# A change to a kernel

A Trainium2 kernel in Tile for eight cores. Each change is traced through the code before it is run; then its result is given, and at the end why.

## The inputs

From the reference program:

~~~python
kernel_name = 'mk_xattn_ffn_d1_seqx_r4_ed9e60'
~~~

The reference program's inputs, by name, type and shape, before any split over the cores:

~~~text
x: bfloat16 [2, 1024, 256]
ctx_1024: bfloat16 [2, 154, 256]
L0_xattn_Wq: bfloat16 [16, 256, 16]
L0_xattn_bq: bfloat16 [16, 16]
L0_xattn_Wk: bfloat16 [16, 256, 16]
L0_xattn_bk: bfloat16 [16, 16]
L0_xattn_Wv: bfloat16 [16, 256, 16]
L0_xattn_bv: bfloat16 [16, 16]
L0_xattn_Wo: bfloat16 [256, 256]
L0_xattn_bo: bfloat16 [256]
L0_ffn_router_w: bfloat16 [8, 256]
L0_ffn_w1: bfloat16 [8, 1024, 256]
L0_ffn_w2: bfloat16 [8, 256, 1024]
~~~

## The kernel

This version passes the check below.

~~~python
from concourse import mybir
from concourse.libnrt import PhysicalAddress, get_dma_mask_from_physical, logical_to_physical_core_id
import concourse.bass as bass
BF = mybir.dt.bfloat16
F32 = mybir.dt.float32
F16 = mybir.dt.float16
ALU = mybir.AluOpType
ACTF = mybir.ActivationFunctionType
AX = mybir.AxisListType
ALL = ("core_a", "core_b", "hbm")
def input_shard_spec():
    return {
        "x": ("core_a", ("core_b", "hbm"), None),
        "ctx_1024": ("core_a", None, None),
        "L0_ffn_w1": (ALL, None, None),
        "L0_ffn_w2": (ALL, None, None),
    }
def kernel(tc, ins, outs):
    nc = tc.nc
    out = outs[0]
    x, ctx = ins["x"], ins["ctx_1024"]
    NCH = 4
    BLK = 64
    NOV = 7
    NB = 8 + NOV
    NCOL = NB * BLK
    PE, ACT, DVE, POOL = (mybir.EngineType.PE, mybir.EngineType.Activation, mybir.EngineType.DVE, mybir.EngineType.Pool)
    with (
        tc.sbuf_pool(name="sb", bufs=1) as sb,
        tc.sbuf_pool(name="wk", bufs=2) as wk,
    ):
        big_n = [0]
        big_cm, tr_cm = tc.psum_pool(name="pbig", bufs=2), tc.psum_pool(name="ptr", bufs=3)
        pbig = big_cm.__enter__()
        ptr = tr_cm.__enter__()
        wm_cm = tc.psum_pool(name="pwm", bufs=1)
        pwm = wm_cm.__enter__()
        def big():
            big_n[0] += 1
            return pbig.tile([128, 2, 512], F32, name=f"big{big_n[0]}", tag="big")
        def trp(shape, dt=BF):
            big_n[0] += 1
            return ptr.tile(list(shape), dt, name=f"tr{big_n[0]}", tag="tr")
        def small(name, shape=(128, 2, 8), dt=F32):
            return sb.tile(list(shape), dt, name=name)
        pid = nc.sync.partition_id()
        nc.scalar.preload_act_table_set("natural_log_exp_and_others")
        w12 = wk.tile([128, 2, 8, 256], BF, name="w12", tag="w12", bufs=1)
        w1n = w12[:, 0, :, :]
        w2n = w12[:, 1, :, :].rearrange("p (t a) d -> p t (a d)", t=2)
        xs = sb.tile([128, 2, 256], BF, name="xs")
        c0 = sb.tile([128, 256], BF, name="c0")
        c1 = sb.tile([32, 256], BF, name="c1")
        wqp = sb.tile([128, 16, 32], BF, name="wqp")
        wkp = sb.tile([128, 16, 32], BF, name="wkp")
        wvp = sb.tile([128, 16, 32], BF, name="wvp")
        wo = sb.tile([128, 2, 264], BF, name="wo")
        bq = sb.tile([1, 16, 32], BF, name="bq")
        bk = sb.tile([1, 16, 32], BF, name="bk")
        bv = sb.tile([1, 256], BF, name="bv")
        bo = sb.tile([1, 256], BF, name="bo")
        rwn = sb.tile([8, 256], BF, name="rwn")
        al = sb.tile([128, 2, 8, 256], BF, name="al")
        nc.vector.memset(bk[:, :, 16:32], 0.0)
        nc.vector.memset(bk[:, :, 16:17], 1.0)
        nc.vector.memset(bq[:, :, 16:32], 0.0)
        w1v = ins["L0_ffn_w1"][0, :, :].rearrange("(t p) d -> p t d", p=128)
        w2v = ins["L0_ffn_w2"][0, :, :].rearrange("(t p) h -> p t h", p=128)
        with nc.allow_non_contiguous_dma("weights are read per head"):
            nc.sync.dma_start(out=xs[:], in_=x[0, :, :].rearrange("(t p) d -> p t d", p=128))
            nc.scalar.dma_start(out=c0[:], in_=ctx[0, 0:128, :])
            nc.scalar.dma_start(out=c1[0:26, :], in_=ctx[0, 128:154, :])
            nc.sync.dma_start(out=wkp[:], in_=ins["L0_xattn_Wk"][:, :, :].rearrange("h (p j) k -> p h (j k)", j=2))
            nc.sync.dma_start(out=wqp[:], in_=ins["L0_xattn_Wq"][:, :, :].rearrange("h (p j) k -> p h (j k)", j=2))
            nc.scalar.dma_start(out=bk[:, :, 0:16], in_=ins["L0_xattn_bk"][:, :].unsqueeze(0))
            nc.scalar.dma_start(out=bq[:, :, 0:16], in_=ins["L0_xattn_bq"][:, :].unsqueeze(0))
            nc.scalar.dma_start(out=rwn[:], in_=ins["L0_ffn_router_w"][:, :])
            nc.scalar.dma_start(out=bv[:], in_=ins["L0_xattn_bv"][:, :].rearrange("h k -> (h k)").unsqueeze(0))
            nc.scalar.dma_start(out=bo[:], in_=ins["L0_xattn_bo"][:].unsqueeze(0))
            for hf in range(2):
                nc.sync.dma_start(out=w1n[:, 4 * hf:4 * hf + 4, :], in_=w1v[:, 4 * hf:4 * hf + 4, :])
                nc.sync.dma_start(out=w2n[:, :, 512 * hf:512 * hf + 512], in_=w2v[:, :, 512 * hf:512 * hf + 512])
                if hf == 0:
                    nc.sync.dma_start(out=wo[:, :, 0:256], in_=ins["L0_xattn_Wo"][:, :].rearrange("(t p) d -> p t d", p=128))
                    nc.sync.dma_start(out=wvp[:], in_=ins["L0_xattn_Wv"][:, :, :].rearrange("h (p j) k -> p h (j k)", j=2))
        send = sb.tile([128, NCH, 1024], BF, name="send")
        every = [sb.tile([128, 8, 1024], BF, name=f"every{q}") for q in range(NCH)]
        with (
            tc.collective(replica_groups=[list(range(8))], shared_outs=[e[:] for e in every] + [al[:]], sems=NCH + 2) as cc,
            tc.manual_schedule(engines={PE, ACT, DVE, POOL}),
        ):
            ident = sb.tile([128, 128], BF, name="ident")
            nc.gpsimd.memset(ident[:], 0.0)
            nc.gpsimd.affine_select(out=ident[:], in_=ident[:], compare_op=ALU.not_equal, fill=1.0,
                                    base=0, pattern=[[-1, 128]], channel_multiplier=1)
            ones = sb.tile([1, 256], BF, name="ones")
            nc.gpsimd.memset(ones[:], 1.0)
            eps = small("eps", (128, 1))
            nc.vector.memset(eps[:], 1e-5)
            wq = sb.tile([128, 2, 16, 32], BF, name="wq")
            wkk = sb.tile([128, 2, 16, 32], BF, name="wkk")
            nc.vector.memset(wkk[:, :, :, 16:32], 0.0)
            nc.vector.memset(wq[:, :, :, 16:32], 0.0)
            qT = [sb.tile([128, 256], BF, name=f"qT{g}") for g in range(4)]
            kT = [sb.tile([128, 160], BF, name=f"kT{g}") for g in range(4)]
            cT = sb.tile([128, 2, 160], BF, name="cT")
            nc.gpsimd.memset(cT[:, :, 154:160], 0.0)
            for g in range(4):
                nc.gpsimd.memset(kT[g][:, 154:160], 0.0)
            def dhalf(ap, dk):
                return ap.rearrange("p (i j) -> p j i", j=2)[:, dk, :]
            xn = sb.tile([128, 2, 256], BF, name="xn")
            st1, mv1 = small("st1", (128, 2, 6)), small("mv1", (128, 2, 2))
            lv1, rs1, sd1 = small("lv1", (128, 2)), small("rs1", (128, 2)), small("sd1", (128, 2))
            for t in range(2):
                nc.vector.bn_stats(st1[:, t, :], xs[:, t, :])
            for t in range(2):
                nc.vector.bn_aggr(mv1[:, t, :], st1[:, t, :])
            nc.scalar.activation(lv1[:], mv1[:, :, 1], ACTF.Ln, bias=eps[:])
            nc.scalar.activation(rs1[:], lv1[:], ACTF.Exp, scale=-0.5)
            for t in range(2):
                nc.vector.tensor_scalar(xn[:, t, :], xs[:, t, :], mv1[:, t, 0:1], rs1[:, t:t + 1], ALU.subtract, ALU.mult)
            pc = trp([128, 2, 160])
            for dk in range(2):
                nc.tensor.transpose(pc[:, dk, 0:128], dhalf(c0[:], dk), ident[:])
                nc.tensor.transpose(pc[:, dk, 128:154], dhalf(c1[0:26, :], dk), ident[0:26, 0:26])
            nc.scalar.copy(cT[:, :, 0:154], pc[:, :, 0:154])
            for j in range(2):
                nc.vector.tensor_copy(wkk[:, j, :, 0:16], wkp[:, :, 16 * j:16 * j + 16])
            xnT = sb.tile([128, 2, 256], BF, name="xnT")
            px = trp([128, 2, 256])
            for t in range(2):
                for dk in range(2):
                    nc.tensor.transpose(px[:, dk, t * 128:(t + 1) * 128], dhalf(xn[:, t, :], dk), ident[:])
            nc.scalar.copy(xnT[:], px[:])
            nc.scalar.activation(sd1[:], lv1[:], ACTF.Exp, scale=0.5)
            rwm, rwc = small("rwm", (8, 1)), sb.tile([8, 256], BF, name="rwc")
            for j in range(2):
                nc.vector.tensor_copy(wq[:, j, :, 0:16], wqp[:, :, 16 * j:16 * j + 16])
            pb = trp([128, 8], F32)
            for g in range(4):
                nc.tensor.matmul(pb[:, g:g + 1], bq[:, 4 * g:4 * g + 4, :].rearrange("p h k -> p (h k)"), ones[:, 0:1], start=True, stop=True)
                nc.tensor.matmul(pb[:, 4 + g:5 + g], bk[:, 4 * g:4 * g + 4, :].rearrange("p h k -> p (h k)"), ones[:, 0:1], start=True, stop=True)
            bqk = small("bqk", (128, 8))
            nc.vector.tensor_copy(bqk[:], pb[:])
            def project_k(gp):
                pk = trp([128, 2, 256], F32)
                for i in range(2):
                    g = 2 * gp + i
                    for dk in range(2):
                        nc.tensor.matmul(pk[:, i, 0:154], wkk[:, dk, 4 * g:4 * g + 4, :].rearrange("p h k -> p (h k)"), cT[:, dk, 0:154], start=(dk == 0), stop=(dk == 1))
                nc.vector.tensor_scalar(kT[2 * gp][:, 0:154], pk[:, 0, 0:154], bqk[:, 4 + 2 * gp:5 + 2 * gp], None, ALU.add)
                nc.scalar.activation(kT[2 * gp + 1][:, 0:154], pk[:, 1, 0:154], ACTF.Identity, bias=bqk[:, 5 + 2 * gp:6 + 2 * gp])
            def project_q(gp):
                pq = big()
                for i in range(2):
                    g = 2 * gp + i
                    for dk in range(2):
                        nc.tensor.matmul(pq[:, i, 0:256], wq[:, dk, 4 * g:4 * g + 4, :].rearrange("p h k -> p (h k)"), xnT[:, dk, :], start=(dk == 0), stop=(dk == 1))
                nc.vector.tensor_scalar(qT[2 * gp][:], pq[:, 0, 0:256], bqk[:, 2 * gp:2 * gp + 1], None, ALU.add)
                nc.scalar.activation(qT[2 * gp + 1][:], pq[:, 1, 0:256], ACTF.Identity, bias=bqk[:, 2 * gp + 1:2 * gp + 2])
            a0 = wk.tile([128, 4, 4, 256], BF, name="a0", tag="a0", bufs=1)
            a1 = sb.tile([128, 4, 256], BF, name="a1")
            def exp0(gp, jp):
                ps = big()
                for i in range(2):
                    for ji in range(2):
                        j, g = 2 * jp + ji, 2 * gp + i
                        nc.tensor.matmul(ps[:, ji, i * 256:(i + 1) * 256], kT[g][32 * j:32 * j + 32, 0:128], qT[g][32 * j:32 * j + 32, :], start=True, stop=True)
                nc.scalar.activation(a0[:, 2 * jp:2 * jp + 2, 2 * gp:2 * gp + 2, :].rearrange("p j g t -> p j (g t)"), ps[:], ACTF.Exp, scale=0.25)
            def exp1(jp):
                ps = big()
                for g in range(4):
                    for ji in range(2):
                        j = 2 * jp + ji
                        nc.tensor.matmul(ps[32 * g:32 * g + 32, ji, 0:256], kT[g][32 * j:32 * j + 32, 128:160], qT[g][32 * j:32 * j + 32, :], start=True, stop=True, tile_position=(32 * j, 32 * g))
                nc.scalar.activation(a1[:, 2 * jp:2 * jp + 2, :], ps[:, :, 0:256], ACTF.Exp, scale=0.25)
            def warm(n):
                pd = pwm.tile([128, 512], F32, name=f"pd{n}_{big_n[0]}", tag="pd")
                for _ in range(n):
                    nc.tensor.matmul(pd[:], ident[:], send[:, 0, 0:512], start=True, stop=True)
            def expert(q, evac):
                p = trp([128, 1024])
                for dk in range(2):
                    for i in range(2):
                        nc.tensor.transpose(p[:, dk * 256 + i * 128:dk * 256 + (i + 1) * 128], w1n[:, 2 * q + i, dk * 128:(dk + 1) * 128], ident[:])
                for i in range(2):
                    for dh in range(2):
                        nc.tensor.transpose(p[:, 512 + i * 256 + dh * 128:512 + i * 256 + (dh + 1) * 128], w2n[:, dh, (2 * q + i) * 128:(2 * q + i + 1) * 128], ident[:])
                evac(send[:, q, :], p[:])
                cc.remote_dma_broadcast_einops(every[q][:], send[:, q, :], remote_sem=cc.sems[q], repeat="R p f -> S p R f")
            onesm = sb.tile([128, 128], BF, name="onesm")
            upper = sb.tile([128, 128], BF, name="upper")
            v0 = sb.tile([128, 4, 4, 17], BF, name="v0")
            v1 = sb.tile([128, 4, 4, 17], BF, name="v1")
            nc.gpsimd.memset(onesm[:], 1.0)
            nc.gpsimd.affine_select(out=upper[:], in_=onesm[:], compare_op=ALU.is_gt, fill=0.0,
                                    base=0, pattern=[[1, 128]], channel_multiplier=-1)
            def iota(name, shape, pattern, base, dt=F32):
                tl = sb.tile(list(shape), dt, name=name)
                nc.gpsimd.iota(tl[:], pattern=pattern, base=base, channel_multiplier=0, allow_small_or_imprecise_dtypes=True)
                return tl
            io = iota("io", [128, NCOL], [[1, NCOL]], 0, F16)
            io8 = iota("io8", [128, 8], [[1, 8]], 0)
            thr2 = iota("thr2", [128, 8], [[BLK, 8]], BLK)
            thr3 = iota("thr3", [128, 3], [[BLK, 3]], BLK)
            cadd = iota("cadd", [128, 8], [[-BLK, 8]], 8 * BLK - BLK)
            e64 = iota("e64", [1, 8], [[BLK, 8]], 0, BF)
            iov = iota("iov", [1, NOV], [[1, NOV]], 0)
            pw8 = small("pw8", (1, NOV))
            for v in range(NOV):
                nc.gpsimd.memset(pw8[:, v:v + 1], float(8 ** v))
            ones8 = small("ones8", (128, 8))
            nc.gpsimd.memset(ones8[:], 1.0)
            incl9 = small("incl9", (128, 9))
            nc.gpsimd.memset(incl9[:], 0.0)
            nc.gpsimd.memset(v0[:, :, :, 16:17], 1.0)
            nc.gpsimd.memset(v1[:], 0.0)
            for g in range(4):
                nc.gpsimd.memset(v1[32 * g:32 * g + 26, :, g, 16:17], 1.0)
            project_k(0)
            project_q(0)
            project_k(1)
            project_q(1)
            nc.vector.tensor_reduce(rwm[:], rwn[:], AX.X, ALU.add)
            nc.vector.tensor_scalar(rwm[:], rwm[:], 1.0 / 256, None, ALU.mult)
            nc.vector.tensor_scalar(rwc[:], rwn[:], rwm[:], None, ALU.subtract)
            exp0(0, 0)
            rw = sb.tile([128, 2, 8], BF, name="rw")
            prw = trp([128, 2, 8])
            for dk in range(2):
                nc.tensor.transpose(prw[:, dk, :], dhalf(rwc[:], dk), ident[0:8, 0:8])
            nc.vector.tensor_copy(rw[:], prw[:])
            woT = sb.tile([128, 2, 256], BF, name="woT")
            pw = trp([128, 2, 256])
            for dk in range(2):
                for i in range(2):
                    nc.tensor.transpose(pw[:, dk, i * 128:(i + 1) * 128], dhalf(wo[:, i, 0:256], dk), ident[:])
            nc.vector.tensor_copy(woT[:], pw[:])
            exp0(0, 1)
            pbc = trp([128, 4], F32)
            for dk in range(2):
                nc.tensor.matmul(pbc[:, dk:dk + 1], bv[:, dk * 128:(dk + 1) * 128], ones[:, 0:1], start=True, stop=True)
                nc.tensor.matmul(pbc[:, 2 + dk:3 + dk], dhalf(bo[:], dk), ones[:, 0:1], start=True, stop=True)
            bcol = small("bcol", (128, 4))
            nc.vector.tensor_copy(bcol[:], pbc[:])
            pwr = trp([128, 2, 8], F32)
            for i in range(2):
                for dk in range(2):
                    nc.tensor.matmul(pwr[:, i, :], woT[:, dk, i * 128:(i + 1) * 128], rw[:, dk, :], start=(dk == 0), stop=(dk == 1))
            nc.vector.tensor_copy(wo[:, :, 256:264], pwr[:])
            expert(0, nc.vector.tensor_copy)
            exp0(1, 0)
            exp0(1, 1)
            bvb = sb.tile([128, 4, 128], BF, name="bvb")
            nc.gpsimd.tensor_copy(bvb[:], bcol[:].unsqueeze(2).to_broadcast([128, 4, 128]))
            pv = trp([128, 512], F32)
            for dk in range(2):
                nc.tensor.matmul(pv[:, 0:256].rearrange("p (h k) -> p h k", h=16), cT[:, dk, 0:128], wvp[:, :, 16 * dk:16 * dk + 16], start=(dk == 0), stop=(dk == 1))
            pv1 = trp([128, 512], F32)
            for g in range(4):
                for dk in range(2):
                    nc.tensor.matmul(pv1[32 * g:32 * g + 32, 0:64].rearrange("p (h k) -> p h k", h=4), cT[:, dk, 128:160], wvp[:, 4 * g:4 * g + 4, 16 * dk:16 * dk + 16], start=(dk == 0), stop=(dk == 1))
            nc.vector.tensor_copy(v0[:, :, :, 0:16], pv[:, 0:256].rearrange("p (g j k) -> p j g k", g=4, j=4))
            for g in range(4):
                nc.vector.tensor_copy(v1[32 * g:32 * g + 26, :, g, 0:16], pv1[32 * g:32 * g + 26, 0:64].rearrange("p (j k) -> p j k", j=4))
            exp1(0)
            pbo = trp([128, 512], F32)
            nc.tensor.matmul(pbo[:, 0:264], bvb[:, 0, :], wo[:, 0, :], start=True, stop=False, skip_group_check=True)
            nc.tensor.matmul(pbo[:, 0:264], bvb[:, 1, :], wo[:, 1, :], start=False, stop=False, skip_group_check=True)
            for dk in range(2):
                nc.tensor.matmul(pbo[:, 256:264], bvb[:, 2 + dk, :], rw[:, dk, :], start=False, stop=False, skip_group_check=True)
            nc.tensor.matmul(pbo[:, 0:256], ones[:, 0:128], bo[:], start=False, stop=True, skip_group_check=True)
            for t in range(2):
                for dk in range(2):
                    nc.tensor.matmul(pbo[:, 272 + t * 8:280 + t * 8], xnT[:, dk, t * 128:(t + 1) * 128], rw[:, dk, :], start=False, stop=(dk == 1), skip_group_check=True)
            exp1(1)
            xb = small("xb", (128, 2, 256))
            xl, blr = small("xl"), small("blr", (128, 8))
            nc.vector.tensor_tensor(xb[:], xs[:], pbo[:, 0:256].unsqueeze(1).to_broadcast([128, 2, 256]), ALU.add)
            nc.vector.tensor_copy(blr[:], pbo[:, 256:264])
            for t in range(2):
                nc.vector.scalar_tensor_tensor(xl[:, t, :], pbo[:, 272 + t * 8:280 + t * 8], sd1[:, t:t + 1], blr[:], ALU.mult, ALU.add)
            expert(1, nc.vector.tensor_copy)
            x2 = small("x2", (128, 2, 256))
            sx = small("sx", (128, 2))
            lg = small("lg")
            den = small("den", (128, 2, 16))
            on = sb.tile([128, 2, 256], BF, name="on")
            onT = sb.tile([128, 2, 256], BF, name="onT")
            def attend(check):
                po = big()
                for t in range(2):
                    pov = po[:, t, 0:272].rearrange("p (j g k) -> p j g k", j=4, g=4)
                    first = True
                    for j in range(4):
                        for g in range(4):
                            nc.tensor.matmul(pov[:, j, g, :], a0[:, j, g, t * 128:(t + 1) * 128], v0[:, j, g, :], start=first, stop=False, skip_group_check=True)
                            first = False
                    for j in range(4):
                        nc.tensor.matmul(pov[:, j, :, :].rearrange("p g k -> p (g k)"), a1[:, j, t * 128:(t + 1) * 128], v1[:, j, :, :].rearrange("p g k -> p (g k)"), start=False, stop=(j == 3), skip_group_check=True)
                rec = wk.tile([128, 2, 16], F32, name="rec", tag="rec")
                dv = po[:, :, 0:272].rearrange("p t (h k) -> p t h k", k=17)[:, :, :, 16]
                nc.vector.reciprocal(rec[:], dv)
                for t in range(2):
                    pov = po[:, t, 0:272].rearrange("p (j g k) -> p j g k", j=4, g=4)
                    nc.vector.tensor_tensor(on[:, t, :].rearrange("p (g j k) -> p j g k", g=4, j=4), pov[:, :, :, 0:16], rec[:, t, :].rearrange("p (j g) -> p j g", j=4).unsqueeze(3).to_broadcast([128, 4, 4, 16]), ALU.mult)
                    if check and t == 1:
                        nc.vector.tensor_scalar(den[:], dv, 1e-25, 1e25, ALU.max, ALU.min)
                        ok = sb.tile([128, 2, 16], BF, name="ok")
                        nc.vector.tensor_tensor(ok[:], den[:], dv, ALU.is_equal)
                    pt = trp([128, 2, 128])
                    for dk in range(2):
                        nc.tensor.transpose(pt[:, dk, :], on[:, t, dk * 128:(dk + 1) * 128], ident[:])
                    if t == 0:
                        nc.scalar.copy(onT[:, :, t * 128:(t + 1) * 128], pt[:])
                    else:
                        nc.vector.tensor_copy(onT[:, :, t * 128:(t + 1) * 128], pt[:])
                ret = None
                if check:
                    pk_ = trp([1, 32], F32)
                    nc.tensor.matmul(pk_[:], onesm[:, 0:1], ok[:].rearrange("p t h -> p (t h)"), start=True, stop=True)
                    okn = sb.tile([1, 1], mybir.dt.int32, name="okn")
                    with nc.allow_low_precision("a count below 2**24"):
                        nc.vector.tensor_reduce(okn[:], pk_[:], AX.X, ALU.add)
                    ret = nc.values_load(okn[0:1, 0:1], engines=(PE, ACT, DVE, POOL),
                                         min_val=0, max_val=4096, skip_runtime_bounds_check_because="a count of 4096 comparisons")
                pp = big()
                for t in range(2):
                    for dk in range(2):
                        nc.tensor.matmul(pp[:, t, 0:264], onT[:, dk, t * 128:(t + 1) * 128], wo[:, dk, :], start=(dk == 0), stop=(dk == 1))
                nc.vector.tensor_tensor(lg[:], pp[:, :, 256:264], xl[:], ALU.add)
                for t in range(2):
                    nc.vector.scalar_tensor_tensor(x2[:, t, :], pp[:, t, 0:256], 1.0, xb[:, t, :], ALU.mult, ALU.add, accum_out=sx[:, t:t + 1])
                return ret
            nok = attend(True)
            expert(2, nc.scalar.copy)
            with tc.If(nok < 4096):
                mpad = sb.tile([128, 2, 4, 4, 32], BF, name="mpad")
                nc.gpsimd.memset(mpad[:], 0.0)
                for t in range(2):
                    for j in range(4):
                        ps = big()
                        for g in range(4):
                            nc.tensor.matmul(ps[:, g // 2, (g % 2) * 154:(g % 2) * 154 + 154], qT[g][32 * j:32 * j + 32, t * 128:(t + 1) * 128], kT[g][32 * j:32 * j + 32, 0:154], start=True, stop=True)
                        for h in range(2):
                            nc.vector.tensor_reduce(mpad[:, t, 2 * h:2 * h + 2, j, 16], ps[:, h, 0:308].rearrange("p (i c) -> p i c", i=2), AX.X, ALU.max, negate=True)
                for g in range(4):
                    pm = trp([128, 256])
                    for t in range(2):
                        nc.tensor.transpose(pm[:, t * 128:(t + 1) * 128], mpad[:, t, g, :, :].rearrange("p j k -> p (j k)"), ident[:])
                    nc.vector.tensor_add(qT[g][:], qT[g][:], pm[:])
                for gp in range(2):
                    for jp in range(2):
                        exp0(gp, jp)
                for jp in range(2):
                    exp1(jp)
                attend(False)
            xn2 = sb.tile([128, 2, 256], BF, name="xn2")
            junk = sb.tile([128, 256], BF, name="junk")
            nm, sq, lv2, rs2, nb = (small(n, (128, 2)) for n in ("nm", "sq", "lv2", "rs2", "nb"))
            nc.scalar.mul(nm[:], sx[:], -1.0 / 256)
            for t in range(2):
                nc.scalar.activation(junk[:], x2[:, t, :], ACTF.Square, bias=nm[:, t:t + 1], accum_out=sq[:, t:t + 1])
            nc.scalar.activation(lv2[:], sq[:], ACTF.Ln, bias=eps[:], scale=1.0 / 256)
            nc.scalar.activation(rs2[:], lv2[:], ACTF.Exp, scale=-0.5)
            for t in range(2):
                nc.scalar.mul(nb[:, t:t + 1], nm[:, t:t + 1], rs2[:, t:t + 1])
                nc.scalar.activation(xn2[:, t, :], x2[:, t, :], ACTF.Identity, bias=nb[:, t:t + 1], scale=rs2[:, t:t + 1])
            warm(1)
            mx, mi = small("mx"), small("mi", dt=mybir.dt.uint32)
            for t in range(2):
                nc.vector.max(mx[:, t, :], lg[:, t, :])
            for t in range(2):
                nc.vector.max_index(mi[:, t, :], mx[:, t, :], lg[:, t, :])
            oh = small("oh", (128, 2, 2, 8))
            nc.vector.tensor_tensor(oh[:], io8[:].unsqueeze(1).unsqueeze(1).to_broadcast([128, 2, 2, 8]), mi[:, :, 0:2].unsqueeze(3).to_broadcast([128, 2, 2, 8]), ALU.is_equal)
            mask = small("mask", dt=BF)
            nc.vector.tensor_tensor(mask[:], oh[:, :, 0, :], oh[:, :, 1, :], ALU.add)
            pr = trp([128, 3, 8], F32)
            nc.tensor.matmul(pr[:, 0, :], ones[:, 0:128], e64[:], start=True, stop=False, skip_group_check=True)
            nc.tensor.matmul(pr[:, 1, :], ones[:, 0:128], e64[:], start=False, stop=False, skip_group_check=True)
            nc.tensor.matmul(pr[:, 2, :], onesm[:], mask[:, 0, :], start=False, stop=False, skip_group_check=True)
            nc.tensor.matmul(pr[:, 2, :], onesm[:], mask[:, 1, :], start=False, stop=False, skip_group_check=True)
            nc.tensor.matmul(pr[:, 0, :], upper[:], mask[:, 0, :], start=False, stop=False, skip_group_check=True)
            nc.tensor.matmul(pr[:, 1, :], onesm[:], mask[:, 0, :], start=False, stop=False, skip_group_check=True)
            nc.tensor.matmul(pr[:, 1, :], upper[:], mask[:, 1, :], start=False, stop=True, skip_group_check=True)
            warm(5)
            cmp3, ov, offs = small("cmp3", (128, 8, 3)), small("ov", (128, 8)), small("offs", (128, 8))
            ge, posf, pp = small("ge"), small("posf"), small("pp", (128, 2, 2, 8))
            pos = small("pos", (128, 2, 2))
            le, lr, lp, li = small("le", (1, NOV, 8)), small("lr", (1, NOV)), small("lp", (1, NOV)), small("li", (1, 1), mybir.dt.int32)
            nc.vector.tensor_tensor(cmp3[:], pr[:, 2, :].unsqueeze(2).to_broadcast([128, 8, 3]), thr3[:].unsqueeze(1).to_broadcast([128, 8, 3]), ALU.is_gt)
            nc.vector.tensor_tensor(ge[:], pr[:, 0:2, :], thr2[:].unsqueeze(1).to_broadcast([128, 2, 8]), ALU.is_ge)
            nc.vector.tensor_reduce(ov[:], cmp3[:], AX.X, ALU.add)
            nc.vector.tensor_tensor_scan(incl9[:, 1:9], ones8[:], ov[:], 0.0, ALU.mult, ALU.add)
            nc.vector.scalar_tensor_tensor(offs[:], incl9[:, 0:8], float(BLK), cadd[:], ALU.mult, ALU.add)
            nc.vector.tensor_tensor(le[:], incl9[0:1, 1:9].unsqueeze(1).to_broadcast([1, NOV, 8]), iov[:].unsqueeze(2).to_broadcast([1, NOV, 8]), ALU.is_le)
            nc.vector.tensor_tensor(ge[:], ge[:], offs[:].unsqueeze(1).to_broadcast([128, 2, 8]), ALU.mult)
            nc.vector.tensor_reduce(lr[:], le[:], AX.X, ALU.add)
            nc.vector.tensor_tensor(posf[:], ge[:], pr[:, 0:2, :], ALU.add)
            nc.vector.scalar_tensor_tensor(lp[:], lr[:], 7.0, pw8[:], ALU.min, ALU.mult)
            nc.vector.tensor_tensor(pp[:], oh[:], posf[:].unsqueeze(2).to_broadcast([128, 2, 2, 8]), ALU.mult)
            with nc.allow_low_precision("a sum of seven octal digits, below 2**24"):
                nc.vector.tensor_reduce(li[:], lp[:], AX.X, ALU.add)
            nc.vector.tensor_reduce(pos[:], pp[:], AX.X, ALU.add)
            expert(3, nc.scalar.copy)
            dl, ex = small("dl", (128, 2, 9)), small("ex", (128, 2, 9))
            nc.gpsimd.tensor_tensor(dl[:, :, 0:8], lg[:], mx[:, :, 0:1].to_broadcast([128, 2, 8]), ALU.subtract)
            nc.gpsimd.tensor_tensor(dl[:, :, 8], mx[:, :, 1], mx[:, :, 0], ALU.subtract)
            nc.gpsimd.tensor_tensor(dl[:], dl[:], rs2[:].unsqueeze(2).to_broadcast([128, 2, 9]), ALU.mult)
            nc.scalar.activation(ex[:].rearrange("p t e -> p (t e)"), dl[:].rearrange("p t e -> p (t e)"), ACTF.Exp)
            for q in range(NCH):
                cc.wait_inc(cc.sems[q], 16, acquire=[every[q][:]])
            wm_cm.__exit__(None, None, None)
            tr_cm.__exit__(None, None, None)
            big_cm.__exit__(None, None, None)
            with (
                tc.psum_pool(name="py", bufs=1, reuse_waits="tile") as py,
                tc.psum_pool(name="ph", bufs=4, reuse_waits="tile") as php,
            ):
                ys = [py.tile([128, 512], F32, name=f"y{i}") for i in range(4)]
                stg = [wk.tile([128, NOV, 1024], BF, name=f"stg{q}", tag="stg", bufs=3) for q in range(NCH)]
                gm = sb.tile([128, 8, 256], BF, name="gm")
                sl = wk.tile([128, 2, 2, NCOL], BF, name="sl", tag="w12", bufs=1)
                sel = [sl[:, t, :, :] for t in range(2)]
                gv = wk.tile([128, 4, NCOL], BF, name="gv", tag="a0", bufs=1)
                xg = sb.tile([128, 2, NCOL], BF, name="xg")
                parts = ((0, 8), (8, NB))
                hgs = {}
                def php_tile(dt=F32):
                    big_n[0] += 1
                    return php.tile([128, 512 if dt == F32 else 1024], dt, name=f"ph{big_n[0]}", tag="ph")
                def weights(q, b):
                    return every[q][:, b, :] if b < 8 else stg[q][:, b - 8, :]
                def select(part):
                    lo, hi = parts[part][0] * BLK, parts[part][1] * BLK
                    for t in range(2):
                        for c in range(2):
                            nc.vector.tensor_scalar(sel[t][:, c, lo:hi], io[:, lo:hi], pos[:, t, c:c + 1], None, ALU.is_equal)
                def gather(part, dk):
                    lo, hi = parts[part][0] * BLK, parts[part][1] * BLK
                    pg = php_tile()
                    for t in range(2):
                        for c in range(2):
                            nc.tensor.matmul(pg[:, 0:hi - lo], xn2[:, t, dk * 128:(dk + 1) * 128], sel[t][:, c, lo:hi], start=(t == 0 and c == 0), stop=(t == 1 and c == 1))
                    if dk == 0:
                        nc.scalar.copy(xg[:, dk, lo:hi], pg[:, 0:hi - lo])
                    else:
                        nc.vector.tensor_copy(xg[:, dk, lo:hi], pg[:, 0:hi - lo])
                def stage(q, lo=0, hi=NOV):
                    for v in range(lo, hi):
                        nc.vector.tensor_copy(stg[q][:, v, :], every[q][:, bass.ds(oexp[v], 1), :].rearrange("p o f -> p (o f)"))
                def up(part, q):
                    lo, hi = parts[part]
                    w = (hi - lo) * BLK
                    for i in range(2):
                        ph = php_tile()
                        for b in range(lo, hi):
                            for dk in range(2):
                                nc.tensor.matmul(ph[:, (b - lo) * BLK:(b - lo + 1) * BLK], weights(q, b)[:, dk * 256 + i * 128:dk * 256 + (i + 1) * 128],
                                                 xg[:, dk, b * BLK:(b + 1) * BLK], start=(dk == 0), stop=(dk == 1))
                        hg = wk.tile([128, 512], BF, name=f"hg{q}_{i}_{part}", tag=f"hg{part}", bufs=6 if part == 0 else 4)
                        nc.scalar.activation(hg[:, 0:w], ph[:, 0:w], ACTF.Gelu)
                        hgs[q, i, part] = hg
                def down(part, q):
                    for i in range(2):
                        for b in range(*parts[part]):
                            p, o = b // 2, b % 2
                            nc.tensor.matmul(ys[p // 2][o * 64:o * 64 + 64, (p % 2) * 256:(p % 2) * 256 + 256],
                                             hgs[q, i, part][:, (b % 8) * BLK:(b % 8 + 1) * BLK], weights(q, b)[:, 512 + i * 256:512 + (i + 1) * 256],
                                             start=(q == 0 and i == 0 and p % 2 == 0), stop=(q == NCH - 1 and i == 1), skip_group_check=True)
                select(0)
                select(1)
                octal = nc.values_load(li[0:1, 0:1], engines=[DVE], min_val=0, max_val=8 ** NOV - 1,
                                       skip_runtime_bounds_check_because="seven octal digits, each a count clamped to 7")
                oexp = [(octal >> (3 * v)) & 7 for v in range(NOV)]
                gather(0, 0)
                gather(0, 1)
                up(0, 0)
                stage(0)
                gather(1, 0)
                gather(1, 1)
                up(0, 1)
                up(0, 2)
                stage(1)
                down(0, 0)
                down(0, 1)
                up(1, 0)
                up(1, 1)
                up(0, 3)
                sme, gt = small("sme", (128, 2)), small("gt", (128, 2, 2))
                nc.vector.tensor_reduce(sme[:], ex[:, :, 0:8], AX.X, ALU.add)
                nc.vector.reciprocal(gt[:, :, 0], sme[:])
                nc.vector.tensor_tensor(gt[:, :, 1], ex[:, :, 8], gt[:, :, 0], ALU.mult)
                gs = []
                for t in range(2):
                    ga, gb, gg = gv[:, 0, :], gv[:, 1, :], gv[:, 2 + t, :]
                    nc.vector.tensor_scalar(ga, io[:], pos[:, t, 0:1], gt[:, t, 0:1], ALU.is_equal, ALU.mult)
                    nc.vector.tensor_scalar(gb, io[:], pos[:, t, 1:2], gt[:, t, 1:2], ALU.is_equal, ALU.mult)
                    nc.gpsimd.tensor_tensor(gg, ga, gb, ALU.add)
                    gs.append(gg)
                stage(2)
                down(1, 0)
                stage(3)
                down(0, 2)
                down(1, 1)
                for hf in range(2):
                    pt = php_tile(BF)
                    ptv = pt[:].rearrange("p (c t) -> p c t", c=4)
                    for ci in range(4):
                        c = 4 * hf + ci
                        n = 128 if c < 7 else 64
                        for t in range(2):
                            nc.tensor.transpose(ptv[0:n, ci, t * 128:(t + 1) * 128], gs[t][:, c * 128:c * 128 + n], ident[:])
                    if hf == 0:
                        nc.vector.tensor_copy(gm[:, 0:4, :], ptv[:, 0:4, :])
                    else:
                        nc.vector.tensor_copy(gm[:, 4:7, :], ptv[:, 0:3, :])
                        nc.vector.tensor_copy(gm[0:64, 7, :], ptv[0:64, 3, :])
                up(1, 2)
                up(1, 3)
                down(0, 3)
                yb = [sb.tile([128, 512], BF, name=f"yb{i}") for i in range(4)]
                nc.vector.tensor_copy(yb[0][:], ys[0][:])
                nc.vector.tensor_copy(yb[1][:], ys[1][:])
                down(1, 2)
                down(1, 3)
                nc.scalar.copy(yb[2][:, 0:256], ys[2][:, 0:256])
                nc.vector.tensor_copy(yb[2][:, 256:512], ys[2][:, 256:512])
                nc.scalar.copy(yb[3][:, 0:256], ys[3][:, 0:256])
                nc.vector.tensor_copy(yb[3][0:64, 256:512], ys[3][0:64, 256:512])
                res = sb.tile([128, 2, 256], BF, name="res")
                for t in range(2):
                    po2 = php_tile()
                    for c in range(8):
                        n = 128 if c < 7 else 64
                        nc.tensor.matmul(po2[:, 0:256], gm[0:n, c, t * 128:(t + 1) * 128], yb[c // 2][0:n, (c % 2) * 256:(c % 2) * 256 + 256], start=(c == 0), stop=(c == 7))
                    nc.vector.tensor_add(res[:, t, :], po2[:, 0:256], x2[:, t, :])
                ov_ = out[:, :, :].rearrange("b s d -> (b s) d").rearrange("(r t p) d -> p t r d", r=8, p=128)
                for t in range(2):
                    for arm in tc.SwitchCoreId([POOL]):
                        rank, me = arm.logical % 8, int(arm) % 128
                        chip = arm.logical - rank
                        root = logical_to_physical_core_id(chip, arm.node_id_4)
                        pa = PhysicalAddress.from_phys(root, node_id=arm.node_id_4)
                        cc.remote_dma(al[:, t, rank, :], res[:, t, :], remote_sem=cc.sems[NCH + t], pid=pa.pnc, routing_id=pa.rid,
                                      dma_engine_mask=get_dma_mask_from_physical(me, root))
                        if rank == 0:
                            total = sum(get_dma_mask_from_physical(logical_to_physical_core_id(chip + r, arm.node_id_4), root).bit_count() for r in range(8))
                            cc.wait_inc(cc.sems[NCH + t], total, acquire=[al[:, t, :, :]])
                with tc.If(pid < 1):
                    for t in range(2):
                        nc.sync.dma_start(out=ov_[:, t], in_=al[:, t, :, :])
~~~

## The check

Each version is built for the chip and then run in the instruction-level simulator with its race detector on. The run must end, and the outputs must be finite and agree with the reference within bounds. A version can fail by a data race, a semaphore race, a deadlock, NaN or inf, wrong values, a read of memory that it has not written, or a refusal by the build. The simulator fills memory that was never written with NaN and refuses most reads of bytes that still belong to an earlier tile. Tile gives a tile its slot at its first write; tiles of one tag take their slots in the order in which the code first writes them, while other ready work may be reordered; a deadlock over slots is found when the kernel is built.

## Change 1, to the kernel above

~~~diff
--- before.py
+++ after.py
@@ -69,19 +69,19 @@
         with nc.allow_non_contiguous_dma("weights are read per head"):
             nc.sync.dma_start(out=xs[:], in_=x[0, :, :].rearrange("(t p) d -> p t d", p=128))
             nc.scalar.dma_start(out=c0[:], in_=ctx[0, 0:128, :])
+            nc.sync.dma_start(out=wkp[:], in_=ins["L0_xattn_Wk"][:, :, :].rearrange("h (p j) k -> p h (j k)", j=2))
             nc.scalar.dma_start(out=c1[0:26, :], in_=ctx[0, 128:154, :])
-            nc.sync.dma_start(out=wkp[:], in_=ins["L0_xattn_Wk"][:, :, :].rearrange("h (p j) k -> p h (j k)", j=2))
             nc.sync.dma_start(out=wqp[:], in_=ins["L0_xattn_Wq"][:, :, :].rearrange("h (p j) k -> p h (j k)", j=2))
-            nc.scalar.dma_start(out=bk[:, :, 0:16], in_=ins["L0_xattn_bk"][:, :].unsqueeze(0))
-            nc.scalar.dma_start(out=bq[:, :, 0:16], in_=ins["L0_xattn_bq"][:, :].unsqueeze(0))
-            nc.scalar.dma_start(out=rwn[:], in_=ins["L0_ffn_router_w"][:, :])
-            nc.scalar.dma_start(out=bv[:], in_=ins["L0_xattn_bv"][:, :].rearrange("h k -> (h k)").unsqueeze(0))
-            nc.scalar.dma_start(out=bo[:], in_=ins["L0_xattn_bo"][:].unsqueeze(0))
+            nc.sync.dma_start(out=bk[:, :, 0:16], in_=ins["L0_xattn_bk"][:, :].unsqueeze(0))
+            nc.sync.dma_start(out=bq[:, :, 0:16], in_=ins["L0_xattn_bq"][:, :].unsqueeze(0))
             for hf in range(2):
                 nc.sync.dma_start(out=w1n[:, 4 * hf:4 * hf + 4, :], in_=w1v[:, 4 * hf:4 * hf + 4, :])
                 nc.sync.dma_start(out=w2n[:, :, 512 * hf:512 * hf + 512], in_=w2v[:, :, 512 * hf:512 * hf + 512])
                 if hf == 0:
+                    nc.sync.dma_start(out=rwn[:], in_=ins["L0_ffn_router_w"][:, :])
                     nc.sync.dma_start(out=wo[:, :, 0:256], in_=ins["L0_xattn_Wo"][:, :].rearrange("(t p) d -> p t d", p=128))
+                    nc.sync.dma_start(out=bv[:], in_=ins["L0_xattn_bv"][:, :].rearrange("h k -> (h k)").unsqueeze(0))
+                    nc.sync.dma_start(out=bo[:], in_=ins["L0_xattn_bo"][:].unsqueeze(0))
                     nc.sync.dma_start(out=wvp[:], in_=ins["L0_xattn_Wv"][:, :, :].rearrange("h (p j) k -> p h (j k)", j=2))
         send = sb.tile([128, NCH, 1024], BF, name="send")
         every = [sb.tile([128, 8, 1024], BF, name=f"every{q}") for q in range(NCH)]
@@ -179,15 +179,17 @@
                 pd = pwm.tile([128, 512], F32, name=f"pd{n}_{big_n[0]}", tag="pd")
                 for _ in range(n):
                     nc.tensor.matmul(pd[:], ident[:], send[:, 0, 0:512], start=True, stop=True)
-            def expert(q, evac):
-                p = trp([128, 1024])
+            turned = {}
+            def turn(q):
+                p = turned[q] = trp([128, 1024])
                 for dk in range(2):
                     for i in range(2):
                         nc.tensor.transpose(p[:, dk * 256 + i * 128:dk * 256 + (i + 1) * 128], w1n[:, 2 * q + i, dk * 128:(dk + 1) * 128], ident[:])
                 for i in range(2):
                     for dh in range(2):
                         nc.tensor.transpose(p[:, 512 + i * 256 + dh * 128:512 + i * 256 + (dh + 1) * 128], w2n[:, dh, (2 * q + i) * 128:(2 * q + i + 1) * 128], ident[:])
-                evac(send[:, q, :], p[:])
+            def share(q, evac):
+                evac(send[:, q, :], turned[q][:])
                 cc.remote_dma_broadcast_einops(every[q][:], send[:, q, :], remote_sem=cc.sems[q], repeat="R p f -> S p R f")
             onesm = sb.tile([128, 128], BF, name="onesm")
             upper = sb.tile([128, 128], BF, name="upper")
@@ -222,10 +224,13 @@
             project_q(0)
             project_k(1)
             project_q(1)
+            exp0(0, 0)
+            exp0(0, 1)
             nc.vector.tensor_reduce(rwm[:], rwn[:], AX.X, ALU.add)
             nc.vector.tensor_scalar(rwm[:], rwm[:], 1.0 / 256, None, ALU.mult)
             nc.vector.tensor_scalar(rwc[:], rwn[:], rwm[:], None, ALU.subtract)
-            exp0(0, 0)
+            turn(0)
+            share(0, nc.vector.tensor_copy)
             rw = sb.tile([128, 2, 8], BF, name="rw")
             prw = trp([128, 2, 8])
             for dk in range(2):
@@ -237,20 +242,18 @@
                 for i in range(2):
                     nc.tensor.transpose(pw[:, dk, i * 128:(i + 1) * 128], dhalf(wo[:, i, 0:256], dk), ident[:])
             nc.vector.tensor_copy(woT[:], pw[:])
-            exp0(0, 1)
             pbc = trp([128, 4], F32)
             for dk in range(2):
                 nc.tensor.matmul(pbc[:, dk:dk + 1], bv[:, dk * 128:(dk + 1) * 128], ones[:, 0:1], start=True, stop=True)
                 nc.tensor.matmul(pbc[:, 2 + dk:3 + dk], dhalf(bo[:], dk), ones[:, 0:1], start=True, stop=True)
             bcol = small("bcol", (128, 4))
             nc.vector.tensor_copy(bcol[:], pbc[:])
+            exp0(1, 0)
             pwr = trp([128, 2, 8], F32)
             for i in range(2):
                 for dk in range(2):
                     nc.tensor.matmul(pwr[:, i, :], woT[:, dk, i * 128:(i + 1) * 128], rw[:, dk, :], start=(dk == 0), stop=(dk == 1))
             nc.vector.tensor_copy(wo[:, :, 256:264], pwr[:])
-            expert(0, nc.vector.tensor_copy)
-            exp0(1, 0)
             exp0(1, 1)
             bvb = sb.tile([128, 4, 128], BF, name="bvb")
             nc.gpsimd.tensor_copy(bvb[:], bcol[:].unsqueeze(2).to_broadcast([128, 4, 128]))
@@ -281,7 +284,8 @@
             nc.vector.tensor_copy(blr[:], pbo[:, 256:264])
             for t in range(2):
                 nc.vector.scalar_tensor_tensor(xl[:, t, :], pbo[:, 272 + t * 8:280 + t * 8], sd1[:, t:t + 1], blr[:], ALU.mult, ALU.add)
-            expert(1, nc.vector.tensor_copy)
+            turn(1)
+            share(1, nc.vector.tensor_copy)
             x2 = small("x2", (128, 2, 256))
             sx = small("sx", (128, 2))
             lg = small("lg")
@@ -299,6 +303,8 @@
                             first = False
                     for j in range(4):
                         nc.tensor.matmul(pov[:, j, :, :].rearrange("p g k -> p (g k)"), a1[:, j, t * 128:(t + 1) * 128], v1[:, j, :, :].rearrange("p g k -> p (g k)"), start=False, stop=(j == 3), skip_group_check=True)
+                if check:
+                    turn(2)
                 rec = wk.tile([128, 2, 16], F32, name="rec", tag="rec")
                 dv = po[:, :, 0:272].rearrange("p t (h k) -> p t h k", k=17)[:, :, :, 16]
                 nc.vector.reciprocal(rec[:], dv)
@@ -323,18 +329,20 @@
                     okn = sb.tile([1, 1], mybir.dt.int32, name="okn")
                     with nc.allow_low_precision("a count below 2**24"):
                         nc.vector.tensor_reduce(okn[:], pk_[:], AX.X, ALU.add)
+                pp = big()
+                for t in range(2):
+                    for dk in range(2):
+                        nc.tensor.matmul(pp[:, t, 0:264], onT[:, dk, t * 128:(t + 1) * 128], wo[:, dk, :], start=(dk == 0), stop=(dk == 1))
+                if check:
+                    share(2, nc.vector.tensor_copy)
+                    turn(3)
                     ret = nc.values_load(okn[0:1, 0:1], engines=(PE, ACT, DVE, POOL),
                                          min_val=0, max_val=4096, skip_runtime_bounds_check_because="a count of 4096 comparisons")
-                pp = big()
-                for t in range(2):
-                    for dk in range(2):
-                        nc.tensor.matmul(pp[:, t, 0:264], onT[:, dk, t * 128:(t + 1) * 128], wo[:, dk, :], start=(dk == 0), stop=(dk == 1))
                 nc.vector.tensor_tensor(lg[:], pp[:, :, 256:264], xl[:], ALU.add)
                 for t in range(2):
                     nc.vector.scalar_tensor_tensor(x2[:, t, :], pp[:, t, 0:256], 1.0, xb[:, t, :], ALU.mult, ALU.add, accum_out=sx[:, t:t + 1])
                 return ret
             nok = attend(True)
-            expert(2, nc.scalar.copy)
             with tc.If(nok < 4096):
                 mpad = sb.tile([128, 2, 4, 4, 32], BF, name="mpad")
                 nc.gpsimd.memset(mpad[:], 0.0)
@@ -404,7 +412,7 @@
             with nc.allow_low_precision("a sum of seven octal digits, below 2**24"):
                 nc.vector.tensor_reduce(li[:], lp[:], AX.X, ALU.add)
             nc.vector.tensor_reduce(pos[:], pp[:], AX.X, ALU.add)
-            expert(3, nc.scalar.copy)
+            share(3, nc.scalar.copy)
             dl, ex = small("dl", (128, 2, 9)), small("ex", (128, 2, 9))
             nc.gpsimd.tensor_tensor(dl[:, :, 0:8], lg[:], mx[:, :, 0:1].to_broadcast([128, 2, 8]), ALU.subtract)
             nc.gpsimd.tensor_tensor(dl[:, :, 8], mx[:, :, 1], mx[:, :, 0], ALU.subtract)
@@ -438,16 +446,14 @@
                     for t in range(2):
                         for c in range(2):
                             nc.vector.tensor_scalar(sel[t][:, c, lo:hi], io[:, lo:hi], pos[:, t, c:c + 1], None, ALU.is_equal)
-                def gather(part, dk):
-                    lo, hi = parts[part][0] * BLK, parts[part][1] * BLK
+                def gather(lo, hi, evac):
+                    n = hi - lo
                     pg = php_tile()
-                    for t in range(2):
-                        for c in range(2):
-                            nc.tensor.matmul(pg[:, 0:hi - lo], xn2[:, t, dk * 128:(dk + 1) * 128], sel[t][:, c, lo:hi], start=(t == 0 and c == 0), stop=(t == 1 and c == 1))
-                    if dk == 0:
-                        nc.scalar.copy(xg[:, dk, lo:hi], pg[:, 0:hi - lo])
-                    else:
-                        nc.vector.tensor_copy(xg[:, dk, lo:hi], pg[:, 0:hi - lo])
+                    for dk in range(2):
+                        for t in range(2):
+                            for c in range(2):
+                                nc.tensor.matmul(pg[:, dk * n:dk * n + n], xn2[:, t, dk * 128:(dk + 1) * 128], sel[t][:, c, lo:hi], start=(t == 0 and c == 0), stop=(t == 1 and c == 1))
+                    evac(xg[:, :, lo:hi], pg[:, 0:2 * n].rearrange("p (k c) -> p k c", k=2))
                 def stage(q, lo=0, hi=NOV):
                     for v in range(lo, hi):
                         nc.vector.tensor_copy(stg[q][:, v, :], every[q][:, bass.ds(oexp[v], 1), :].rearrange("p o f -> p (o f)"))
@@ -464,8 +470,11 @@
                         nc.scalar.activation(hg[:, 0:w], ph[:, 0:w], ACTF.Gelu)
                         hgs[q, i, part] = hg
                 def down(part, q):
-                    for i in range(2):
-                        for b in range(*parts[part]):
+                    lo, hi = parts[part]
+                    order = [(i, b) for i in range(2) for b in range(lo, hi)]
+                    if q == NCH - 1:
+                        order = [(i, b) for p in range(lo // 2, (hi + 1) // 2) for i in range(2) for b in range(2 * p, min(2 * p + 2, hi))]
+                    for i, b in order:
                             p, o = b // 2, b % 2
                             nc.tensor.matmul(ys[p // 2][o * 64:o * 64 + 64, (p % 2) * 256:(p % 2) * 256 + 256],
                                              hgs[q, i, part][:, (b % 8) * BLK:(b % 8 + 1) * BLK], weights(q, b)[:, 512 + i * 256:512 + (i + 1) * 256],
@@ -475,12 +484,12 @@
                 octal = nc.values_load(li[0:1, 0:1], engines=[DVE], min_val=0, max_val=8 ** NOV - 1,
                                        skip_runtime_bounds_check_because="seven octal digits, each a count clamped to 7")
                 oexp = [(octal >> (3 * v)) & 7 for v in range(NOV)]
-                gather(0, 0)
-                gather(0, 1)
+                gather(0, 256, nc.scalar.copy)
+                gather(256, 512, nc.vector.tensor_copy)
                 up(0, 0)
                 stage(0)
-                gather(1, 0)
-                gather(1, 1)
+                gather(512, 768, nc.scalar.copy)
+                gather(768, NCOL, nc.vector.tensor_copy)
                 up(0, 1)
                 up(0, 2)
                 stage(1)
@@ -526,17 +535,18 @@
                 nc.vector.tensor_copy(yb[1][:], ys[1][:])
                 down(1, 2)
                 down(1, 3)
-                nc.scalar.copy(yb[2][:, 0:256], ys[2][:, 0:256])
-                nc.vector.tensor_copy(yb[2][:, 256:512], ys[2][:, 256:512])
-                nc.scalar.copy(yb[3][:, 0:256], ys[3][:, 0:256])
+                nc.scalar.copy(yb[2][:], ys[2][:])
+                nc.vector.tensor_copy(yb[3][:, 0:256], ys[3][:, 0:256])
                 nc.vector.tensor_copy(yb[3][0:64, 256:512], ys[3][0:64, 256:512])
                 res = sb.tile([128, 2, 256], BF, name="res")
-                for t in range(2):
-                    po2 = php_tile()
-                    for c in range(8):
-                        n = 128 if c < 7 else 64
-                        nc.tensor.matmul(po2[:, 0:256], gm[0:n, c, t * 128:(t + 1) * 128], yb[c // 2][0:n, (c % 2) * 256:(c % 2) * 256 + 256], start=(c == 0), stop=(c == 7))
-                    nc.vector.tensor_add(res[:, t, :], po2[:, 0:256], x2[:, t, :])
+                pos2 = [php_tile(), php_tile()]
+                for lo, hi in ((0, 4), (4, 8)):
+                    for t in range(2):
+                        for c in range(lo, hi):
+                            n = 128 if c < 7 else 64
+                            nc.tensor.matmul(pos2[t][:, 0:256], gm[0:n, c, t * 128:(t + 1) * 128], yb[c // 2][0:n, (c % 2) * 256:(c % 2) * 256 + 256], start=(c == 0), stop=(c == 7))
+                        if hi == 8:
+                            nc.vector.tensor_add(res[:, t, :], pos2[t][:, 0:256], x2[:, t, :])
                 ov_ = out[:, :, :].rearrange("b s d -> (b s) d").rearrange("(r t p) d -> p t r d", r=8, p=128)
                 for t in range(2):
                     for arm in tc.SwitchCoreId([POOL]):
~~~

### Trace

1. The hunks, in order.
 a. Loads: `wkp` is issued before `c1`; `bk`, `bq`, `rwn`, `bv` and `bo` move to `nc.sync`, the last three inside `if hf == 0`.
 b. `expert` splits into `turn(q)` (eight transposes into a `tr` tile kept in `turned[q]`) and `share(q, evac)` (copy to `send[:, q, :]`, broadcast on `cc.sems[q]`).
 c. `exp0(0, 0)` and `exp0(0, 1)` move ahead of the `rwm` lines; `turn(0)`/`share(0)` precede `prw`; `exp0(1, 0)` precedes `pwr`.
 d. `turn(1)`/`share(1)` stand where `expert(1)` stood.
 e. In `attend`, `turn(2)` follows the `po` matmuls. After `pp` come `share(2)`, `turn(3)` and the moved `values_load`, all under `if check`.
 f. `share(3)` replaces `expert(3)`.
 g. `gather(lo, hi, evac)` puts both `dk` in one PSUM tile; there are four calls.
 h. `down` walks p-pairs first when q is 3.
 i. `yb[2]` and `yb[3]` copies change engine; `pos2` holds two open output tiles.

2. Loads. Every moved load keeps its destination and source. `rwn` is first read by `tensor_reduce(rwm[:], rwn[:]...)`, `bv` and `bo` by the `pbc` matmuls, `bk` and `bq` by `pb`. The memsets on `bk[:, :, 16:32]` and the load of `bk[:, :, 0:16]` touch different columns. Does the later queue position of `rwn` expose a stale read? Tile tracks the write of the tile and places the semaphore wait, and no load waits on compute, so no cycle arises.

3. First `turn`/`share`. The eight transposes cover columns 0..511 for w1 and 512..1023 for w2: 1024 bf16 elements are 2048 bytes, one bank. DVE order is now `rwm`, `rwc`, the `send[:, 0, :]` copy, `rw`, `woT`. PE order is `turn(0)`, `prw`, `pw`, `pbc`. With three `tr` slots, turned[0], `prw` and `pw` can be held together, and `pbc` needs one release. The oldest is turned[0], released by the DVE copy, which needs only the finished transposes and precedes the `rw` copy. No DVE instruction before that copy needs `pbc`. The `prw` transposes need `rwc`, earlier on DVE. The slots turn over.

4. The moved `exp0` calls use tag `big`, two slots. `exp0(0, 0)` and `exp0(0, 1)` follow `project_q(1)`, and read `kT` and `qT` for g 0 and 1, written by `project_k(0)` and `project_q(0)`. `exp0(1, 0)` reads g 2 and 3, written by `project_k(1)` and `project_q(1)`. Each of these `big` tiles is drained by ACT, or by DVE and ACT, in the same order as PE fills them. Closed.

5. `turn(2)` inside `attend`. Each `po` half has received its `j == 3` matmul, so PE leaves no unfinished sum. The `tr` sequence is turned[2], pt (t=0), pt (t=1), `pk_`, turned[3]. turned[2] stays held until `share(2)`. Can `pk_` find a slot? pt (t=0) is released by `nc.scalar.copy(onT...)`, which needs only pt's transposes. So `pk_` takes that slot. `turn(3)` comes after `pp` on PE; by then pt (t=1) is drained by DVE, `pk_` by the `okn` reduce, and turned[2] by `share(2)`, none of which needs `turn(3)`. No cycle.

6. turned[3] across the `tc.If`. It is written before `tc.If(nok < 4096)` and read at `share(3)` after `pr`. Does it starve the block's `pm` tiles (four) or attend's `pt` tiles (two)? Two other slots stay free: `pm` is released by its `tensor_add`, `pt` by ACT or DVE. Were slots handed out strictly by rotation, the next tile after two others would need turned[3]'s slot, but slots come from a pool of free ones, so a held slot is passed over. `pr` likewise takes a free one; `share(3)` on ACT waits only on `turn(3)`. PSUM total is 2 x 2 + 3 + 1 = 8 banks, unchanged.

7. Values load. `ret = None` still precedes `if check:`, and `okn` is reduced earlier in program order. With `check` False neither `turn` nor `share` runs, and `pp` is still computed. The name `pp` is local to `attend`. `share(2)` on DVE reads PSUM and writes SBUF, which is legal; its broadcast then depends on that copy. `send` slices 0..3 are disjoint, and `warm` reads slice 0, written by `share(0)`.

8. `w12` reuse. `sl` shares tag `w12`, one slot, and is first written by `select(0)`. The last reader of `w12` is `turn(3)`, now earlier than before. Released in time.

9. Gather. First trip lo=0, hi=256, n=256: dk=0 writes columns 0..255, dk=1 writes 256..511, exactly one bank. Does the dk=1 `start` damage dk=0's sum? The Trainium skill's PSUM page says `first_mm` clears the bits of the whole bank but not the data. All four dk=0 matmuls are issued before it, and matmuls complete in program order, so the finished sum survives. Last trip lo=768, hi=960: n=192, columns 0..191 and 192..383, read as `pg[:, 0:384]` in shape [128, 2, 192], matching `xg[:, :, 768:960]`. The four ranges 0–256, 256–512, 512–768 and 768–960 cover all of `xg`. `up(0, 0)` reads columns 0..511 after two gathers; `up(1, 0)` reads 512..959 after the other two. `ph` still sees four gather tiles in four slots.

10. `down` at q=3. Part 0: p runs 0..3 with b = 2p, 2p+1 and i = 0, 1, giving 16 matmuls. Part 1: p runs 4..7; at p=7 `min(16, 15)` leaves only b=14, giving 14 matmuls, as range(8, 15) twice does. `start` needs q == 0, whose order is untouched, so no bits are cleared late. `stop` for p=0 now precedes p=1's i=0 matmul in the same bank; the skill says `last_mm` has no observable effect, the columns differ, and the group check is skipped. Both `hgs[3, i, part]` exist from `up`.

11. `yb`. `ys[2]` is written in full by b=8..11. `ys[3][:, 0:256]` has b=12, 13; columns 256.. have b=14 on partitions 0..63 only, and the copy still takes `[0:64]`. No unwritten PSUM is read.

12. `pos2`. The two tiles are separate `ph` slots, each a full 2048-byte bank. Order: t=0 c 0..3, t=1 c 0..3, t=0 c 4..7 then its add, t=1 c 4..7 then its add. Two sums are open at once, but in different banks, so t=1's `start` at c=0 cannot clear t=0's bits. c=0..3 read `yb[0]` and `yb[1]`; c=7 uses n=64 on `yb[3][0:64, 256:512]`, just written. Older `ph` tiles are drained by Gelu and the `gm` copies, which need nothing from `pos2`.

13. Weighing. The riskiest new access is turned[3], a PSUM tile held over the `If`; the two other `tr` slots and free-pool allocation close it. Next is the shared gather bank, closed by the order of the dk loop. No step reached a fault, so the forecast is a pass.

Verdict before the run: it passes the check (chance of passing: 88 in 100).

### Result

The version deadlocked.

~~~text
concourse.bass_interp.DeadlockException: Deadlock detected!
Tile tr38_584 (needed by I-525, BassTileConditionalBlock from kernel.py::346) is waiting for a slot of tag 'tr' of pool 'ptr' (bufs=3); only 1 of that tag's slots is held (by tr29_507), but this control-flow block can't start until as many are free as its body uses.
If the tiles on a line above must be live at the same time, raise bufs= for their tag or give some of them another tag.
Core 0, ins I-712, InstActivation from kernel.py::370 deadlocked waiting for instruction I-704, InstTensorScalarPtr from kernel.py::343 to complete in instruction I-712
Core 0, ins I-712, InstActivation from kernel.py::370 deadlocked waiting for instruction I-703, InstTensorScalarPtr from kernel.py::343 to complete in instruction I-712
Core 0, ins I-712, InstActivation from kernel.py::370 deadlocked waiting for instruction I-525, BassTileConditionalBlock from kernel.py::346 to start in instruction I-712
Core 0, ins I-713, InstActivation from kernel.py::372 deadlocked waiting for instruction I-712, InstActivation from kernel.py::370 to complete in instruction I-713
Core 0, ins I-713, InstActivation from kernel.py::372 deadlocked waiting for instruction I-703, InstTensorScalarPtr from kernel.py::343 to complete in instruction I-713
Core 0, ins I-714, InstActivation from kernel.py::372 deadlocked waiting for instruction I-713, InstActivation from kernel.py::372 to complete in instruction I-714
Core 0, ins I-714, InstActivation from kernel.py::372 deadlocked waiting for instruction I-704, InstTensorScalarPtr from kernel.py::343 to complete in instruction I-714
Core 0, ins I-714, InstActivation from kernel.py::372 deadlocked waiting for instruction I-712, InstActivation from kernel.py::370 to complete in instruction I-714
Core 0, ins I-715, InstActivation from kernel.py::373 deadlocked waiting for instruction I-713, InstActivation from kernel.py::372 to complete in instruction I-715
[cut]
~~~

## Trying a fix

The message says the block at line 346, `tc.If(nok < 4096)`, needs tag 'tr' slots for tr38, but tr29 holds one of three. Counting `big_n`, tr29 is the tile of `turn(3)`; after it the block's eight `ps` tiles are 30 to 37, so tr38 is its first `pm`. Four `pm` and two `pt` tiles make the body use all three slots, and all must be free before it starts. The moved `turn(3)` fills a tile whose only reader, `share(3, nc.scalar.copy)`, stands after the block: a cycle, which step 6 dismissed. Lines 370 to 373 are ACT work behind the block. One repair is to release tr29 before it. Moving `share(3)` ahead keeps the early `turn(3)` and needs no PSUM bank; all eight are taken. Only this `turn`/`share` pair spans an `If`.

~~~diff
--- before.py
+++ after.py
@@ -344,4 +344,5 @@
                 return ret
             nok = attend(True)
+            share(3, nc.scalar.copy)
             with tc.If(nok < 4096):
                 mpad = sb.tile([128, 2, 4, 4, 32], BF, name="mpad")
@@ -413,5 +414,4 @@
                 nc.vector.tensor_reduce(li[:], lp[:], AX.X, ALU.add)
             nc.vector.tensor_reduce(pos[:], pp[:], AX.X, ALU.add)
-            share(3, nc.scalar.copy)
             dl, ex = small("dl", (128, 2, 9)), small("ex", (128, 2, 9))
             nc.gpsimd.tensor_tensor(dl[:, :, 0:8], lg[:], mx[:, :, 0:1].to_broadcast([128, 2, 8]), ALU.subtract)
~~~

The ACT copy needs only the transposes of `turn(3)`, so tr29 is released before the block and all three slots can be free. The two `big` slots are drained by then too. The broadcast on `cc.sems[3]` moves earlier, but `every[3]` is read only behind its `wait_inc`, and `send[:, 3, :]` is written once. The remaining risk is a race or wrong value that the build-time deadlock hid in the gather or output hunks; recounting them showed none. Chance of passing: 90 in 100.

The patched version passed the check.

The run confirms that releasing `turned[3]` before `tc.If(nok < 4096)` removes the deadlock, and no second fault shows; the patched version was not run on a chip. The patch cures the fault. It keeps the early `turn(3)` but gives up the late place of `share(3)`: its copy now stands on ACT ahead of the block. Moving `turn(3)` behind the block is another place, at the cost of the early transposes. No run tested the gather or output hunks alone.

## Why change 1 failed

The rule that decides the case is in the message: the block "can't start until as many are free as its body uses". Two free slots do not meet a need of three, although one after another the body's tiles could pass through them.

The other half of the cycle is the order on ACT. The copy in `share(3)` stands behind the listed activations, and those wait for the block to start.

Before the change `expert(2, nc.scalar.copy)` filled and drained its tile ahead of the `If`, and `expert(3, nc.scalar.copy)` did both after it, so no `tr` slot had to stay held at block entry.

On a chip. The build stops while the instructions are being ordered, so no program exists and nothing reaches a chip.

The trace in hindsight. Step 6 went wrong. It asked the right question about `turned[3]`, then closed it with "Two other slots stay free" and "a held slot is passed over". It assumed that tiles inside the `If` get slots one by one as they are written. Its claim that `share(3)` on ACT "waits only on `turn(3)`" is false too: in the failing version that copy stands behind ACT work that needs the block, and the deadlock shows that it was not moved ahead. A block is scheduled as one unit, and must find its slots free before it starts. Comparing the slots left free at block entry with those that the body uses would have shown it.

Step 13 repeated the claim. The PSUM total of eight banks in step 6 is right, but it says nothing about free slots at block entry.

To carry over. When a change leaves a tile with its first write before a `tc.If` and its last read after it, count the tag's free slots against those that the block's body uses, at most `bufs` (here four `pm` and two `pt` tiles use all three): the block needs those slots free before it starts.
